# A change to a kernel

A Trainium2 kernel in raw Bass. Each change is traced through the code before it is run; then its result is given, and at the end why.

## The inputs

The reference program's inputs, by name, type and shape:

~~~text
x: float32 [128, 32, 128]
ctx_1024: float32 [128, 257, 128]
mask_BxS2_bk0: bool [128, 257]
mask_Bx1x1xS2_if1: int32 [128, 1, 1, 257]
L0_xattn_g1: float32 [128]
L0_xattn_b1: float32 [128]
L0_xattn_g2: float32 [128]
L0_xattn_b2: float32 [128]
L0_xattn_Wq: float32 [128, 1024]
L0_xattn_Wkv: float32 [128, 2048]
L0_xattn_Wout: float32 [1024, 128]
L0_attn_W_in: float32 [128, 128]
L0_attn_b_in: float32 [128]
L0_attn_W_gate: float32 [128, 128]
L0_attn_b_gate: float32 [128]
L0_attn_forget_lambda: float32 [128]
L0_ffn_w_gate: float32 [384, 128]
L0_ffn_w_up: float32 [384, 128]
L0_ffn_w_down: float32 [128, 384]
L1_xattn_W_q: float32 [128, 128]
L1_xattn_b_q: float32 [128]
L1_xattn_W_k: float32 [128, 128]
L1_xattn_b_k: float32 [128]
L1_xattn_W_v: float32 [128, 128]
L1_xattn_b_v: float32 [128]
L1_xattn_W_o: float32 [128, 128]
L1_xattn_b_o: float32 [128]
L1_attn_W_qkv: float32 [128, 384]
L1_attn_b_qkv: float32 [384]
L1_attn_W_proj: float32 [128, 128]
L1_attn_b_proj: float32 [128]
L1_ffn_gate_w: float32 [16, 128]
L1_ffn_w_gate_up: float32 [16, 128, 128]
L1_ffn_w_down: float32 [16, 64, 128]
L1_ffn_shared_w_gate: float32 [352, 128]
L1_ffn_shared_w_up: float32 [352, 128]
L1_ffn_shared_w_down: float32 [128, 352]
L1_ffn_shared_gate_w: float32 [1, 128]
~~~

## The kernel

This version passes the check below. Parts that the changes do not touch are left out, as marked.

~~~python
from contextlib import ExitStack
import numpy as np
import concourse.bass as bass
from concourse import mybir
F32 = mybir.dt.float32
BF16 = mybir.dt.bfloat16
F32R = mybir.dt.float32r
U8 = mybir.dt.uint8
I32 = mybir.dt.int32
ALU = mybir.AluOpType
ACT = mybir.ActivationFunctionType
AX = mybir.AxisListType
ds = bass.ds
P = 128
B, L, D = 128, 32, 128
N_CTX = 257
TOK = B * L
TILES = TOK // P
BPT = P // L
CH = 512
CHUNKS = TOK // CH
H = 16
DH0 = 64
DH1 = D // H
GROUPS = 4
# ... lines 26 to 35 stand in the diff
FB0 = FF0 // P
WBLK = 32
E_N, E_FF = 16, 64
PAIRS = E_N // 2
SH_FF = 352
SH_BLOCKS = [(0, 128), (128, 128), (256, 96)]
# ... lines 42 to 48 left out
def ln_stats(k, stack, name, extra=None):
# ... lines 50 to 57 left out
    with nc.Block() as block:
        @block.vector
        def _(dve):
# ... lines 61 to 63 left out
            first = int(extra is not None)
# ... lines 65 to 99 left out
def layer_norm_T(k, name, yT):
    nc = k.nc
    with ExitStack() as stack:
        mean, rstd = ln_stats(k, stack, name)
        z = stack.enter_context(nc.sbuf_tensor(f"{name}_z", [P, 2, 4, D], F32))
        bank = [stack.enter_context(nc.psum_tensor(f"{name}_ps{u}", [P, CH], F32)) for u in range(2)]
        z_ready, turned, copied = k.sem(f"{name}_z_ready"), k.sem(f"{name}_turned"), k.sem(f"{name}_copied")
        with nc.Block() as block:
# ... lines 108 to 119 left out
            def _(pe):
                pe.sem_inc(turned, 2)
                with pe.Fori(0, CHUNKS // 4) as g:
                    for i in range(4):
                        c, u = g * 4 + i, i % 2
                        pe.wait_ge(z_ready, c + 1)
                        pe.wait_ge(copied, c + 1)
                        for j in range(4):
                            last = nc.tensor.transpose(bank[u][:, j * P:(j + 1) * P], z[:, u, j, :], k.ident[:])
                        last.then_inc(turned, 1)
            @block.scalar
            def _(act):
                act.sem_inc(copied, 2)
                with act.Fori(0, CHUNKS // 4) as g:
                    for i in range(4):
                        c, u = g * 4 + i, i % 2
# ... lines 136 to 141 stand in the diff
    sb = lambda name, shape, dt=F32: keep.enter_context(nc.sbuf_tensor(name, shape, dt))
    k.x = sb("x", [P, TILES * D])
    k.stats = sb("stats", [P, TILES + 1, 6])
    k.ident = sb("ident", [P, P])
# ... lines 146 to 150 left out
    k.head_in_group4 = sb("head_in_group4", [P, BPT * HG])
    k.group_of_feature = sb("group_of_feature", [GROUPS, P])
    k.batch_in_tile = sb("batch_in_tile", [P, BPT])
# ... lines 154 to 158 left out
    k.bo, k.bproj = sb("bo", [P, D]), sb("bproj", [P, D])
    k.w_in, k.w_gate = sb("w_inT", [P, P]), sb("w_gateT", [P, P])
    k.wq1, k.wk1, k.wv1, k.wo1 = (sb(n, [P, P]) for n in ("wq1T", "wk1T", "wv1T", "wo1T"))
# ... lines 162 to 166 left out
    ROWS = 12
    k.cols = sb("cols", [P, ROWS])
    (k.b_in, k.b_gate, k.lam, k.bq1, k.bk1, k.bv1, k.bq2, k.bk2, k.bv2, k.g2c, k.b2c, k.shg) = (
        k.cols[:, j:j + 1] for j in range(ROWS))
    k.xattn0_weights = ExitStack()
    k.A, k.U = (k.xattn0_weights.enter_context(nc.sbuf_tensor(n, [P, H, P], F32)) for n in ("A", "U"))
    with ExitStack() as stack:
        tb = lambda name, shape, dt=F32: stack.enter_context(nc.sbuf_tensor(name, shape, dt))
        rows = tb("rows", [ROWS, D])
# ... lines 176 to 182 left out
        m0, m1 = tb("m0", [B, N_CTX], U8), tb("m1", [B, N_CTX], I32)
        m0b, m1b = tb("m0b", [B, N_CTX], BF16), tb("m1b", [B, N_CTX], BF16)
# ... lines 185 to 190 left out
        turned, copied = k.sem("weights_turned"), k.sem("weights_copied")
        stats_ready = k.sem("x_stats_ready")
        rows_ready, mask_ready, mask_stored = k.sem("shared_gate_row"), k.sem("mask_ready"), k.sem("mask_stored")
        first = [(wkv0[:], io["L0_xattn_Wkv"]), (wq0[:], io["L0_xattn_Wq"]),
                 (wout0[:], io["L0_xattn_Wout"].rearrange("(p r) d -> r p d", r=P))]
        loads = [
# ... lines 197 to 249 left out
        groups = turns + products + later_turns
# ... lines 251 to 256 left out
        with nc.Block() as block:
# ... lines 258 to 285 left out
            def _(dve):
# ... lines 287 to 290 left out
                    last.then_inc(stats_ready, 1)
                dve.wait_ge(stats_ready, TILES // 4)
# ... lines 293 to 299 stand in the diff
                    nc.vector.tensor_reduce(qs[:, j, 0, :], blocks(w[:]), AX.X, ALU.max, apply_absolute_value=True)\
                        .then_inc(quant, 1)
# ... lines 302 to 307 left out
                for j, w in enumerate((fg, fu, fd)):
                    nc.vector.tensor_tensor(flat(qt, j), blocks(w[:]), spread(qs[:, j, 1, :]), ALU.mult).then_inc(quant, 1)
# ... lines 310 to 312 left out
                for j, w in enumerate((fg, fu, fd)):
                    nc.vector.tensor_tensor(blocks(w[:]), flat(qt, j), spread(qs[:, j, 0, :]), ALU.mult).then_inc(quant_ready, 1)
# ... lines 315 to 347 left out
def wait(eng, sem, count):
    if not isinstance(count, int) or count > 0:
        eng.wait_ge(sem, count)
def wait_apart(k, eng, sem, count):
    eng.wait_ge(sem, count)
    eng.sem_inc(k.passed, 1)
def run_steps(eng, step, lead, lag=0):
    for s in range(-lead, 8):
        step(s // 8, s % 8)
    with eng.Fori(1, B // 8 - 1) as g:
        for j in range(8):
            step(g, j)
    for s in range(B - 8, B + lag):
        step(s // 8, s % 8)
def live(g, j, ahead, n=B):
    return not isinstance(g, int) or 0 <= 8 * g + j + ahead < n
def xattn0_inputs(k, io, stack):
    nc = k.nc
    k.latT = stack.enter_context(nc.sbuf_tensor("latT", [P, TOK], F32))
    k.tailT = stack.enter_context(nc.sbuf_tensor("tailT", [P, B], F32))
    with ExitStack() as st:
# ... lines 369 to 371 left out
        bank = [st.enter_context(nc.psum_tensor(f"lat_ps{u}", [P, CH], F32)) for u in range(2)]
        tail_ps = st.enter_context(nc.psum_tensor("lat_ps_tail", [P, P], F32))
        z2_ready, turned, copied = k.sem("lat_z2_ready"), k.sem("lat_turned"), k.sem("lat_copied")
        scaled, affine_ready, stored = k.sem("lat_scaled"), k.sem("lat_affine_ready"), [k.sem(f"lat_stored{u}") for u in range(2)]
        tail_z, tail_scaled, tail_turned, tail_stored = (k.sem(f"ctx_tail_{n}") for n in ("z", "scaled", "turned", "stored"))
# ... lines 377 to 445 left out
def xattn0(k, io):
    nc = k.nc
    with ExitStack() as stack:
        xattn0_inputs(k, io, stack)
        sb = lambda name, shape, dt=F32: stack.enter_context(nc.sbuf_tensor(name, shape, dt))
        psum = lambda name: stack.enter_context(nc.psum_tensor(name, [P, CH], F32))
        sem = k.sem
        raw = sb("a_raw", [P, 8, 2, D])
# ... lines 454 to 459 left out
        kept = sb("a_kept", [P, 2, BPT, N_CTX], BF16)
        bias = sb("a_bias", [P, 8, KEYS0])
# ... lines 462 to 464 left out
        prob = sb("a_prob", [P, 2, GROUPS, KEYS0])
        prob_tail = sb("a_prob_tail", [P, 2, 2, 2, HALF])
        rsum, rinv = sb("a_rsum", [P, 2, GROUPS]), sb("a_rinv", [P, 2, GROUPS])
        probT = sb("a_probT", [P, 3, CH])
        oT = sb("a_oT", [P, H, P])
        score_ps, turn_ps = [psum("a_score0"), psum("a_score1")], [psum("a_turn0"), psum("a_turn1")]
        out_ps = stack.enter_context(nc.psum_tensor("a_out", [P, 2, CH], F32))
        ctx_ps, q_ps = psum("a_ctx"), psum("a_q")
        proj_ps = ctx_ps[:, 2 * P:2 * P + D]
        raw_loaded = [sem(f"a_raw_loaded{j}") for j in range(8)]
        kept_loaded = [sem(f"a_kept_loaded{u}") for u in range(2)]
        tail_loaded = [sem(f"a_tail_loaded{u}") for u in range(2)]
        stats_ready, mv_ready, var_ready, rstd_ready = sem("a_stats_ready"), sem("a_mv_ready"), sem("a_var_ready"), sem("a_rstd_ready")
        z_ready, scaled, xn_ready = sem("a_z_ready"), sem("a_scaled"), sem("a_xn_ready")
        ctx_turned, xnT_hi, xnT_ready, keys_hi, keys_ready = (sem(f"a_{n}") for n in ("ctx_turned", "xnT_hi", "xnT_ready", "tile_keys_hi", "tile_keys_ready"))
        q_ready, q_hi, q_copied = sem("a_q_ready"), sem("a_q_hi"), sem("a_q_copied")
        scored, masked, exped, rinv_ready, prob_ready = (sem(f"a_{n}") for n in ("scored", "masked", "exped", "rinv_ready", "prob_ready"))
        turned, probT_ready = [sem(f"a_turned{n}") for n in range(3)], [sem(f"a_probT_ready{n}") for n in range(3)]
        out_ready, oT_ready, proj_ready, x_added = (sem(f"a_{n}") for n in ("out_ready", "oT_ready", "proj_ready", "x_added"))
        zeroed, tail_prob_ready = sem("a_zeroed"), sem("a_tail_prob_ready")
        x_stats_ready = sem("a_x_stats_ready")
        LEAD, LAG = 5, 1
        def tile_of(g, j, ahead=0):
            return g * 2 + (j + ahead) // 4
# ... lines 489 to 565 left out
                def mask(g, j, grp):
                    s, n, par = g * 8 + j, (j + 1) % 8, (j + 1) % 2
                    if n % 4 == 0 and grp == 0:
                        dve.wait_ge(keys_ready, tile_of(g, j, 1) + 1)
                    wait_apart(k, dve, scored, s * 4 + (5 + grp))
                    nc.vector.tensor_tensor_reduce(
                        out=neg[:, grp, :], in0=score_ps[grp % 2][:, 0:KEYS0], in1=bias[:, n, :], scale=-DH0 ** -0.5,
                        scalar=3.4e38, op0=ALU.add, op1=ALU.min, accum_out=nmax[:, par, grp:grp + 1]).then_inc(masked, 1)
# ... lines 574 to 635 left out
                def exp(g, j, grp):
                    s, par = g * 8 + j, (j + 1) % 2
                    act.wait_ge(masked, s * 4 + (5 + grp))
                    nc.scalar.activation(prob[:, par, grp, :], neg[:, grp, :], ACT.Exp, bias=nmax[:, par, grp:grp + 1],
                                         scale=-1.0, accum_out=rsum[:, par, grp:grp + 1]).then_inc(exped, 1)
# ... lines 641 to 682 left out
                def score(g, j, grp):
                    s, n, un, bn = g * 8 + j, (j + 1) % 8, (j + 1) // 4 % 2, (j + 1) % 4
                    if grp == 0:
                        pe.wait_ge(xnT_ready, s + 2)
                        if bn == 0:
                            pe.wait_ge(keys_ready, tile_of(g, j, 1) + 1)
                            pe.wait_ge(q_copied, tile_of(g, j, 1) * 4 + 4)
                    wait(pe, masked, s * 4 + (3 + grp))
                    for p, (a, c) in enumerate(PASSES):
                        last = nc.tensor.matmul(score_ps[grp % 2][:, 0:even(KEYS0)], qT[:, a, un, bn, 4 * grp:4 * grp + 4, :],
                                                xnT[:, c, n, :], start=(p == 0), stop=(p == len(PASSES) - 1))
                    last.then_inc(scored, 1)
# ... lines 695 to 771 left out
def rglru0(k, io):
    nc = k.nc
    with ExitStack() as stack:
        sb = lambda name, shape: stack.enter_context(nc.sbuf_tensor(name, shape, F32))
        psum = lambda name: stack.enter_context(nc.psum_tensor(name, [P, CH], F32))
        sem = k.sem
# ... lines 778 to 786 left out
        in_ps, rec_ps = [psum("r_in0"), psum("r_in1")], [psum("r_rec0"), psum("r_rec1")]
# ... lines 788 to 936 left out
        rows = st.enter_context(nc.sbuf_tensor(f"{name}_rows", [P, n, P], F32))
# ... lines 938 to 966 left out
def ffn0(k, io):
    nc = k.nc
    with ExitStack() as stack:
        sb = lambda name, shape: stack.enter_context(nc.sbuf_tensor(name, shape, F32))
        sem = k.sem
# ... lines 972 to 1163 left out
        down_ps, turn_ps = ([stack.enter_context(nc.psum_tensor(f"f_{n}{u}", [P, CH], F32)) for u in range(2)] for n in ("down", "turn"))
        x_stats_ready, o_scaled, o_quantised, down_done, down_copied, turned, added = (
            sem(f"f_{n}") for n in ("x_stats_ready", "o_scaled", "o_quantised", "down_done", "down_copied", "turned", "added"))
        with nc.Block() as block:
# ... lines 1168 to 1211 left out
            def _(pe):
# ... lines 1213 to 1219 left out
                with pe.Fori(0, CHUNKS // 2) as g:
# ... lines 1221 to 1223 left out
                    for u in range(2):
                        pe.wait_ge(down_copied, c + (u + 2))
                        pe.wait_ge(added, c + 1)
                        for j in range(4):
                            last = nc.tensor.transpose(turn_ps[u][:, j * P:(j + 1) * P], part[:, u, j * P:(j + 1) * P], k.ident[:])
                        last.then_inc(turned, 1)
def xattn1(k, io):
    nc = k.nc
    sem = k.sem
# ... lines 1233 to 1239 stand in the diff
            z = st.enter_context(nc.sbuf_tensor("b_ln_z", [P, 2, 4, D], F32))
            ln_ps = [st.enter_context(nc.psum_tensor(f"b_ln_ps{u}", [P, CH], F32)) for u in range(2)]
# ... lines 1242 to 1251 stand in the diff
                    sp.dma_start(tail[:], io["ctx_1024"][:, N_CTX - 1, :]).then_inc(tail_loaded, 16)
                    sp.wait_ge(v_copied, 1)
                    sp.dma_start(k.v_tail_dram, v_tail[:]).then_inc(v_stored, 16)
                    sp.wait_ge(v_stored, 16)
                @block.tensor
                def _(pe):
                    def queries(c):
                        pe.wait_ge(ln_copied, c + 1)
                        wait(pe, copied, c - 1)
                        nc.tensor.matmul(q_ps[c % 2][:], k.wq1[:], yT[:, c * CH:(c + 1) * CH], start=True, stop=True).then_inc(projected, 1)
                    for c in range(CHUNKS):
                        pe.wait_ge(z_ready, c + 1)
                        wait(pe, ln_copied, c - 1)
                        for j in range(4):
                            last = nc.tensor.transpose(ln_ps[c % 2][:, j * P:(j + 1) * P], z[:, c % 2, j, :], k.ident[:])
                        last.then_inc(ln_turned, 1)
                        if c > 0:
                            queries(c - 1)
# ... lines 1270 to 1277 stand in the diff
                    def queries(c):
                        act.wait_ge(projected, c + 1)
                        nc.scalar.activation(q_all[:, c * CH:(c + 1) * CH], q_ps[c % 2][:], ACT.Identity, bias=k.bq1).then_inc(copied, 1)
                    for c in range(CHUNKS):
                        act.wait_ge(ln_turned, c + 1)
                        nc.scalar.activation(yT[:, c * CH:(c + 1) * CH], ln_ps[c % 2][:], ACT.Copy).then_inc(ln_copied, 1)
                        if c > 0:
                            queries(c - 1)
                    queries(CHUNKS - 1)
# ... lines 1287 to 1292 stand in the diff
                            t = c * 4 + j
                            last = nc.vector.tensor_scalar(z[:, c % 2, j, :], k.x[:, t * D:(t + 1) * D], mean[:, t:t + 1],
                                                           rstd[:, t:t + 1], ALU.subtract, ALU.mult)
                        last.then_inc(z_ready, 1)
                    dve.wait_ge(tail_turned, 1)
# ... lines 1298 to 1339 stand in the diff
                def load_raw(g, j):
                    sp.dma_start(raw[:, j % 8], io["ctx_1024"][ds(g * 8 + j, 1), 0:2 * P, :].rearrange(
                        "b (t p) d -> p (b t) d", p=P)).then_inc(raw_loaded[j % 8], 16)
                def load_kept(t, u):
                    sp.dma_start(kept[:, u], k.keep1[ds(t * BPT, BPT), :].unsqueeze(0).broadcast_to([P, BPT, N_CTX]))\
                        .then_inc(kept_loaded[u], 16)
                def load_v_rows(t, u):
# ... lines 1347 to 1367 stand in the diff
                        wait(sp, last_ready, (t + 1) * BPT)
                        load_v_rows(t + 2, u)
                load_kept(0, 0)
                for j in range(3):
                    load_raw(0, j)
# ... lines 1373 to 1389 stand in the diff
                            pool.wait_ge(v_rows_loaded[(j + 1) // 4 % 2], (g + (j + 1) // 8 + 1) * 16)
                        pool.wait_ge(exped, s * 4 + 8)
                        wait(pool, out_ready, s)
                        nc.gpsimd.tensor_tensor(last_part[:, par].rearrange("p (g f) -> p g f", g=GROUPS),
                                                v_rows[:, (j + 1) // 4 % 2, n].rearrange("p (g f) -> p g f", g=GROUPS),
                                                prob[:, n, :, N_CTX - 1:N_CTX].broadcast_to([P, GROUPS, L]), ALU.mult).then_inc(last_ready, 1)
                        pool.wait_ge(rinv_ready, s + 2)
# ... lines 1397 to 1517 stand in the diff
                                                start=False, stop=(kt == 1), skip_group_check=True)
# ... lines 1519 to 1561 stand in the diff
def run_tiles(eng, step, lead, lag):
    for t in range(-lead, 4):
# ... lines 1564 to 1569 left out
def live_tile(g, u, ahead):
    return not isinstance(g, int) or 0 <= 4 * g + u + ahead < TILES
def attn1(k, io):
    nc = k.nc
    sem = k.sem
    POOL_HEADS = 12
    with ExitStack() as stack:
        sb = lambda name, shape, dt=F32: stack.enter_context(nc.sbuf_tensor(name, shape, dt))
        psum = lambda name: stack.enter_context(nc.psum_tensor(name, [P, CH], F32))
        mean, rstd = ln_stats(k, stack, "s_ln")
        z, y = sb("s_z", [P, 2, D]), sb("s_y", [P, 4, BPT, HG, L])
        q, keys = sb("s_q", [P, 2, P]), sb("s_keys", [P, 2, P])
# ... lines 1582 to 1585 left out
        probT, out, oT = sb("s_probT", [P, GROUPS, P]), sb("s_out", [P, 2, D]), sb("s_oT", [P, P])
        query_row, mask_row = sb("s_query_row", [L, P], BF16), sb("s_mask_row", [L, H, L], BF16)
        y_ps, qk_ps, v_ps, turn_ps, out_ps, proj_ps = (psum(f"s_{n}_ps") for n in ("y", "qk", "v", "turn", "out", "proj"))
        score_ps = [psum("s_score0"), psum("s_score1")]
        rows_ready, z_ready, y_turned, y_ready, qk_done, q_ready, keys_ready, spread_pool, spread_act, v_done, v_ready, biased = (
            sem(f"s_{n}") for n in ("rows_ready", "z_ready", "y_turned", "y_ready", "qk_done", "q_ready", "keys_ready", "spread_pool",
                                    "spread_act", "v_done", "v_ready", "biased"))
        scored, max_ready, shift_ready, exped, sum_ready, rinv_ready, turned, probT_ready = (
            sem(f"s_{n}") for n in ("scored", "max_ready", "shift_ready", "exped", "sum_ready", "rinv_ready", "turned", "probT_ready"))
        out_done, out_ready, out_turned, oT_ready, proj_done, x_added = (
            sem(f"s_{n}") for n in ("out_done", "out_ready", "out_turned", "oT_ready", "proj_done", "x_added"))
        x_stats_ready = sem("s_x_stats_ready")
        LEAD, LAG = 5, 2
        row_wide = lambda a, n: a.unsqueeze(2).broadcast_to([P, H, n])
        with nc.Block() as block:
            @block.gpsimd
            def _(pool):
                def step(g, u):
# ... lines 1604 to 1613 left out
                    if live_tile(g, u, 4):
                        xt = k.x[:, ds((t + 4) * D, D)]
# ... lines 1616 to 1619 left out
            def _(dve):
                def step(g, u):
# ... lines 1622 to 1630 left out
                    if live_tile(g, u, -2):
                        dve.wait_ge(proj_done, t - 1)
                        dve.wait_ge(biased, t - 1)
                        xt = k.x[:, ds((t - 2) * D, D)]
# ... lines 1635 to 1700 left out
            def _(pe):
                def step(g, u):
# ... lines 1703 to 1707 left out
                    if live_tile(g, u, 1):
# ... lines 1709 to 1713 left out
                        nc.tensor.matmul(score_ps[n][:], query_row[:], mask_row[:].rearrange("p h l -> p (h l)"), start=True, stop=False,
                                         skip_group_check=True)
                        for b in range(BPT):
                            rows = slice(b * L, (b + 1) * L)
# ... lines 1718 to 1759 left out
        last = nc.tensor.matmul(out, w(a), x(b), start=(start and n == 0), stop=(stop and n == len(PASSES) - 1))
    return last
def moe_routing(k, yT, y, share, sh_row, weights, loads):
    nc = k.nc
    sem = k.sem
    GRP = CH // P
    with ExitStack() as stack:
        sb = lambda name, shape, dt=F32: stack.enter_context(nc.sbuf_tensor(name, shape, dt))
        psum = lambda name: stack.enter_context(nc.psum_tensor(name, [P, CH], F32))
        logitT = sb("mr_logitT", [E_N, 2, CH])
        logits, rest, marked, first, second = (sb(f"mr_{n}", [P, TILES, E_N]) for n in ("logits", "rest", "marked", "first", "second"))
# ... lines 1771 to 1775 left out
        routed, copied, turned, gathered, y_hi, y_lo, loaded, w_hi, w_lo = (
            sem(f"mr_{n}") for n in ("routed", "copied", "turned", "gathered", "y_hi", "y_lo", "loaded", "w_hi", "w_lo"))
# ... lines 1778 to 1927 left out
def moe1(k, io):
    nc = k.nc
    sem = k.sem
    ITEMS = PAIRS + len(SH_BLOCKS)
    LAST = CHUNKS // 2
    with ExitStack() as stack:
        sb = lambda name, shape: stack.enter_context(nc.sbuf_tensor(name, shape, F32))
# ... lines 1935 to 1953 left out
        psum = lambda name: stack.enter_context(nc.psum_tensor(name, [P, CH], F32))
# ... lines 1955 to 1964 left out
        experts_copied, shared_taken, total_ready, turned, x_added = (
            sem(f"m_{n}") for n in ("experts_copied", "shared_taken", "total_ready", "turned", "x_added"))
        rows = lambda j: P if j < PAIRS else SH_BLOCKS[j - PAIRS][1]
# ... lines 1968 to 2120 left out
    def sem(name):
        k.in_use.append(nc.alloc_semaphore(name=name))
        return k.in_use[-1]
    k.sem = sem
# ... lines 2125 to 2164 left out
        step = 1
# ... lines 2166 to 2189 left out
~~~

## The check

Each version is built for the chip and then run in the instruction-level simulator with its race detector on. The run must end, and the outputs must be finite and agree with the reference within bounds. A version can fail by a data race, a semaphore race, a deadlock, NaN or inf, wrong values, a read of memory that it has not written, or a refusal by the build. The simulator fills memory that was never written with NaN and refuses most reads of bytes that still belong to an earlier tile. The race detector takes semaphore waits and drains, with what follows from them, as order. Queue order serves between TensorE's matmuls and transposes, except in the row-tile case below; on another engine it does not order a compute instruction's write after an earlier compute instruction's read, whatever the distance. It also counts as data races, when nothing orders them, two engines on one PSUM bank and 32-partition quadrant, reads included; two matmuls from different row tiles of one tiling mode into one bank and quadrant; and two Pool instructions in which different Q7 cores both read or both write the same 16 partitions, the cores being counted from each operand's start partition. A wait on an engine's compute instruction covers its earlier compute instructions. Most reads of SBUF or PSUM bytes last written under another tensor's name are refused, padding included.

## Change 1, to the kernel above

~~~diff
--- before.py
+++ after.py
@@ -26,10 +26,11 @@
 HG = H // GROUPS
 KEYS0 = N_CTX + L
 TAIL0 = L + 1
+N_BLOCKS = 2 * P // L
+KEY_STEP = P // L
 HALF = P // 2
 EPS = 1e-5
 NEG0 = 3e38
-NEG1 = 1e9
 RNE = 12582912.0
 QMAX = 32767.0
 FF0 = 384
@@ -136,6 +137,8 @@
                         act.wait_ge(turned, c + 3)
                         nc.scalar.activation(yT[:, ds(c * CH, CH)], bank[u][:], ACT.Copy).then_inc(copied, 1)
                 act.wait_ge(copied, CHUNKS + 2)
+def key_order(cols, kt):
+    return cols.rearrange("p (j t c) -> p t c j", j=KEY_STEP, t=2)[:, kt]
 def setup(k, io):
     nc = k.nc
     keep = k.keep
@@ -293,7 +296,10 @@
                 dve.wait_ge(loaded, 16 * len(by_sync))
                 dve.wait_ge(pool_loaded, 16 * len(by_pool))
                 nc.vector.tensor_copy(m0b[:], m0[:]).then_inc(mask_ready, 1)
-                nc.vector.tensor_scalar(m1b[:], m1[:], 0.0, None, ALU.not_equal).then_inc(mask_ready, 1)
+                for kt in range(2):
+                    nc.vector.tensor_scalar(key_order(m1b[:, 0:2 * P], kt), m1[:, kt * P:(kt + 1) * P].rearrange("b (c j) -> b c j", j=KEY_STEP),
+                                            0.0, None, ALU.not_equal)
+                nc.vector.tensor_scalar(m1b[:, 2 * P:N_CTX], m1[:, 2 * P:N_CTX], 0.0, None, ALU.not_equal).then_inc(mask_ready, 1)
                 blocks = lambda a: a.rearrange("p j (n e) -> p (j n) e", e=WBLK)
                 spread = lambda a: a.unsqueeze(2).broadcast_to([P, FB0 * D // WBLK, WBLK])
                 for j, w in enumerate((fg, fu, fd)):
@@ -1233,7 +1239,7 @@
     with ExitStack() as stack:
         sb = lambda name, shape, dt=F32: stack.enter_context(nc.sbuf_tensor(name, shape, dt))
         q_all = sb("b_q", [P, TOK])
-        tailT = sb("b_tailT", [P, B])
+        k_tail = sb("b_k_tail", [P, B])
         with ExitStack() as st:
             yT = st.enter_context(nc.sbuf_tensor("b_yT", [P, TOK], F32))
             mean, rstd = ln_stats(k, st, "b_ln")
@@ -1242,10 +1248,12 @@
             z_ready, ln_turned, ln_copied = sem("b_ln_z_ready"), sem("b_ln_turned"), sem("b_ln_copied")
             tail, v_tail = (st.enter_context(nc.sbuf_tensor(n, [B, D], F32)) for n in ("b_tail", "b_v_tail"))
             q_ps = [st.enter_context(nc.psum_tensor(f"b_q_ps{u}", [P, CH], F32)) for u in range(2)]
-            tail_ps, v_ps = (st.enter_context(nc.psum_tensor(n, [P, P], F32)) for n in ("b_tail_ps", "b_v_tail_ps"))
-            projected, copied, tail_loaded, tail_turned, tail_ready, v_done, v_copied, v_stored = (
+            tail_ps, v_ps, bv_ps = (st.enter_context(nc.psum_tensor(n, [P, P], F32)) for n in ("b_tail_ps", "b_v_tail_ps", "b_bv_ps"))
+            tailT = st.enter_context(nc.sbuf_tensor("b_tailT", [P, B], F32))
+            bv = st.enter_context(nc.sbuf_tensor("b_bv", [P, P], F32))
+            projected, copied, tail_loaded, tail_turned, tail_ready, v_done, v_copied, v_stored, bv_ready, bv_done, bo_ready, k_done, k_copied = (
                 sem(f"b_pre_{n}") for n in ("projected", "copied", "tail_loaded", "tail_turned", "tail_ready", "v_done",
-                                            "v_copied", "v_stored"))
+                                            "v_copied", "v_stored", "bv_ready", "bv_done", "bo_ready", "k_done", "k_copied"))
             with nc.Block() as block:
                 @block.sync
                 def _(sp):
@@ -1270,8 +1278,11 @@
                         if c == 4:
                             pe.wait_ge(tail_loaded, 16)
                             nc.tensor.transpose(tail_ps[:], tail[:], k.ident[:]).then_inc(tail_turned, 1)
+                            pe.wait_ge(bv_ready, 1)
+                            nc.tensor.matmul(bv_ps[:], bv[:], k.wo1[:], start=True, stop=True).then_inc(bv_done, 1)
                     pe.wait_ge(tail_ready, 1)
                     nc.tensor.matmul(v_ps[:], tailT[:], k.wv1[:], start=True, stop=True).then_inc(v_done, 1)
+                    nc.tensor.matmul(tail_ps[:], k.wk1[:], tailT[:], start=True, stop=True).then_inc(k_done, 1)
                     queries(CHUNKS - 1)
                 @block.scalar
                 def _(act):
@@ -1287,6 +1298,7 @@
                     act.wait_ge(copied, CHUNKS)
                 @block.vector
                 def _(dve):
+                    nc.vector.tensor_copy(bv[:], k.bv1.broadcast_to([P, P])).then_inc(bv_ready, 1)
                     for c in range(CHUNKS):
                         wait(dve, ln_turned, c - 1)
                         for j in range(4):
@@ -1298,42 +1310,48 @@
                     nc.vector.tensor_copy(tailT[:], tail_ps[:]).then_inc(tail_ready, 1)
                     dve.wait_ge(v_done, 1)
                     nc.vector.tensor_copy(v_tail[:], v_ps[:]).then_inc(v_copied, 1)
+                    dve.wait_ge(bv_done, 1)
+                    nc.vector.tensor_tensor(k.bo[:], bv_ps[:], k.bo[:], ALU.add).then_inc(bo_ready, 1)
+                    dve.wait_ge(k_done, 1)
+                    nc.vector.tensor_scalar(k_tail[:], tail_ps[:], k.bk1, None, ALU.add).then_inc(k_copied, 1)
+                    dve.wait_ge(bo_ready, 1)
+                    dve.wait_ge(k_copied, 1)
         raw = sb("b_raw", [P, 8, 2, D])
         W0, C0 = 0, P
-        turned_in = sb("b_turned_in", [P, 8, P + N_CTX])
+        turned_in = sb("b_turned_in", [P, 8, 3 * P])
         kept = sb("b_kept", [P, 2, BPT, N_CTX], BF16)
         bias = sb("b_bias", [P, 8, N_CTX])
         v_rows = sb("b_v_rows", [P, 2, BPT, D])
         qbd = sb("b_qbd", [P, 2, BPT, HG, L])
-        kT = sb("b_kT", [P, 4, N_CTX])
+        kT = sb("b_kT", [P, 8, N_CTX])
         v = sb("b_v", [P, 8, 2, D])
         neg = sb("b_neg", [P, 2, GROUPS, N_CTX])
         nmax = sb("b_nmax", [P, 2, GROUPS])
         prob = sb("b_prob", [P, 4, GROUPS, N_CTX])
         rsum, rinv = sb("b_rsum", [P, 4, GROUPS]), sb("b_rinv", [P, 4, GROUPS])
-        blocks, probT = sb("b_blocks", [P, 2, 4, 2, GROUPS, L]), sb("b_probT", [P, 2, 4, 2, GROUPS, L])
+        blocks, probT = sb("b_blocks", [P, 2, N_BLOCKS, GROUPS, L]), sb("b_probT", [P, 2, 4, 2, GROUPS, L])
         last_part = sb("b_last_part", [P, 2, D])
         weight = sb("b_weight", [P, 2, D])
-        own = sb("b_own", [P, BPT, HG, L])
-        oT_sum, oT = sb("b_oT_sum", [P, P]), sb("b_oT", [P, P])
+        own = sb("b_own", [P, 2, HG, BPT, L])
         psum = lambda name: stack.enter_context(nc.psum_tensor(name, [P, CH], F32))
         score_ps = [psum(f"b_score{g}") for g in range(GROUPS)]
         k_ps, v_ps = psum("b_k"), psum("b_v_ps")
         out_ps, in_ps = psum("b_out"), psum("b_in")
-        proj_ps = out_ps[:, P:2 * P]
+        proj_ps = score_ps[GROUPS - 1][:, 3 * P:4 * P]
         raw_loaded = [sem(f"b_raw_loaded{j}") for j in range(8)]
         kept_loaded, v_rows_loaded = ([sem(f"b_{n}_loaded{u}") for u in range(2)] for n in ("kept", "v_rows"))
         in_turned, in_copied, keys_ready, q_ready = sem("b_in_turned"), sem("b_in_copied"), sem("b_tile_keys_ready"), sem("b_q_ready")
         k_done, k_ready, v_done, v_ready = (sem(f"b_{n}") for n in ("k_done", "k_ready", "v_done", "v_ready"))
         scored, masked, exped, rinv_ready = (sem(f"b_{n}") for n in ("scored", "masked", "exped", "rinv_ready"))
         blocks_ready, probT_loaded = sem("b_blocks_ready"), [sem(f"b_probT_loaded{u}") for u in range(2)]
-        out_ready, weight_ready, last_ready, own_ready, sum_ready, oT_ready, proj_ready, x_added = (
-            sem(f"b_{n}") for n in ("out_ready", "weight_ready", "last_ready", "own_ready", "sum_ready", "oT_ready",
-                                    "proj_ready", "x_added"))
+        out_ready, weight_ready, last_ready, own_ready, proj_ready, x_added = (
+            sem(f"b_{n}") for n in ("out_ready", "weight_ready", "last_ready", "own_ready", "proj_ready", "x_added"))
         x_stats_ready, biased = sem("b_x_stats_ready"), sem("b_biased")
-        LEAD, LAG = 5, 2
+        LEAD, LAG, TURN = 5, 1, 2
         def tile_of(g, j, ahead=0):
             return g * 2 + (j + ahead) // 4
+        def probT_loads(g, j):
+            return (g * 4 + (j // 2 + 1)) * 64
         with nc.Block() as block:
             @block.sync
             def _(sp):
@@ -1347,21 +1365,20 @@
                     sp.dma_start(v_rows[:, u], k.v_tail_dram[ds(t * BPT, BPT), :].unsqueeze(0).broadcast_to([P, BPT, D]))\
                         .then_inc(v_rows_loaded[u], 16)
                 def spread_prob(g, j):
-                    s, n = g * 8 + j, (j + 1) % 2
-                    sp.wait_ge(blocks_ready, s + 2)
-                    wait(sp, out_ready, s)
+                    s, n = g * 8 + j, (j + TURN) % 2
+                    sp.wait_ge(blocks_ready, s + TURN + 1)
+                    wait(sp, out_ready, s + TURN - 1)
                     for i in range(4):
                         sp.dma_start(probT[:, n, i].rearrange("p t g l -> p (t g l)"),
-                                     blocks[i * L:(i + 1) * L, n].rearrange("c r t g l -> c r (t g l)")).then_inc(probT_loaded[n], 16)
+                                     blocks[i * L:(i + 1) * L, n].rearrange("c (r t) g l -> c r (t g l)", t=2)).then_inc(probT_loaded[n], 16)
                 def step(g, j):
                     s, t, u, b = g * 8 + j, tile_of(g, j), j // 4, j % 4
                     if live(g, j, 8):
                         wait(sp, in_turned, s + 1)
                         load_raw(g + 1, j)
-                    if live(g, j, 1):
+                    if live(g, j, TURN):
                         spread_prob(g, j)
-                    if b == 1 and live(g, j, 8):
-                        wait(sp, k_ready, (t + 1) * BPT)
+                    if b == 0 and live(g, j, 8):
                         wait(sp, keys_ready, t + 1)
                         load_kept(t + 2, u)
                     if b == 3 and live(g, j, 8):
@@ -1373,17 +1390,13 @@
                 run_steps(sp, step, LEAD)
             @block.gpsimd
             def _(pool):
+                def keys(t, u, loads):
+                    slots = slice(4 * u, 4 * u + 4)
+                    nc.gpsimd.tensor_copy(kT[:, slots, N_CTX - 1:N_CTX], k_tail[:, ds(t * BPT, BPT)].unsqueeze(2))
+                    wait_apart(k, pool, kept_loaded[u], loads * 16)
+                    nc.gpsimd.tensor_scalar(bias[:, slots, :], kept[:, u], NEG0, -NEG0, ALU.mult, ALU.add).then_inc(keys_ready, 1)
                 def step(g, j):
                     s, t, u, b = g * 8 + j, tile_of(g, j), j // 4, j % 4
-                    if b == 0 and live(g, j, 4):
-                        wait(pool, scored, t * BPT)
-                        nc.gpsimd.tensor_tensor(
-                            qbd[:, 1 - u], q_all[:, ds((t + 1) * P, P)].rearrange("p (b l) -> p b l", l=L).unsqueeze(2).broadcast_to([P, BPT, HG, L]),
-                            k.head_in_group4[:].rearrange("p (b h) -> p b h", h=HG).unsqueeze(3).broadcast_to([P, BPT, HG, L]),
-                            ALU.mult).then_inc(q_ready, 1)
-                    if b == 2 and live(g, j, 0):
-                        xt = k.x[:, ds(t * D, D)]
-                        nc.gpsimd.tensor_tensor(xt, xt, k.bo[:], ALU.add).then_inc(biased, 1)
                     if live(g, j, 1):
                         n, par = (j + 1) % 4, (j + 1) % 2
                         if n == 0:
@@ -1397,121 +1410,124 @@
                         nc.gpsimd.tensor_tensor(weight[:, par].rearrange("p (g f) -> p g f", g=GROUPS),
                                                 k.own_value[:].rearrange("p (g f) -> p g f", g=GROUPS),
                                                 rinv[:, n, :].unsqueeze(2).broadcast_to([P, GROUPS, L]), ALU.mult).then_inc(weight_ready, 1)
-                    if b == 3 and live(g, j, 8):
-                        slots = slice(4 * u, 4 * u + 4)
-                        wait(pool, k_done, (t + 1) * BPT)
-                        wait(pool, v_done, (t + 1) * BPT)
-                        nc.gpsimd.tensor_copy(turned_in[:, slots, C0 + N_CTX - 1:C0 + N_CTX], tailT[:, ds((t + 2) * BPT, BPT)].unsqueeze(2))
+                    if b == 0 and live(g, j, 4):
+                        wait(pool, scored, t * BPT)
+                        nc.gpsimd.tensor_tensor(
+                            qbd[:, 1 - u], q_all[:, ds((t + 1) * P, P)].rearrange("p (b l) -> p b l", l=L).unsqueeze(2).broadcast_to([P, BPT, HG, L]),
+                            k.head_in_group4[:].rearrange("p (b h) -> p b h", h=HG).unsqueeze(3).broadcast_to([P, BPT, HG, L]),
+                            ALU.mult).then_inc(q_ready, 1)
+                    if b == 2 and live(g, j, 6):
                         wait(pool, masked, (t + 1) * BPT * GROUPS)
-                        wait_apart(k, pool, kept_loaded[u], (g + 2) * 16)
-                        nc.gpsimd.tensor_scalar(bias[:, slots, :], kept[:, u], NEG1, -NEG1, ALU.mult, ALU.add).then_inc(keys_ready, 1)
-                run_steps(pool, step, LEAD)
+                        keys(t + 2, u, g + 2)
+                    if b == 2 and live(g, j, 0):
+                        xt = k.x[:, ds(t * D, D)]
+                        nc.gpsimd.tensor_tensor(xt, xt, k.bo[:], ALU.add).then_inc(biased, 1)
+                keys(0, 0, 1)
+                run_steps(pool, step, LEAD, LAG)
             @block.vector
             def _(dve):
                 def mask(g, j, grp):
-                    s, n, par = g * 8 + j, (j + 2) % 8, j % 2
+                    s, n, par = g * 8 + j, (j + 3) % 8, (j + 1) % 2
                     if grp == 0:
                         if n % 4 == 0:
-                            dve.wait_ge(keys_ready, tile_of(g, j, 2) + 1)
-                        wait_apart(k, dve, scored, s + 3)
+                            dve.wait_ge(keys_ready, tile_of(g, j, 3) + 1)
+                        wait_apart(k, dve, scored, s + 4)
+                    if grp == GROUPS - 1 and j % 4 == 0 and live(g, j, -1):
+                        wait_apart(k, dve, proj_ready, tile_of(g, j))
                     nc.vector.tensor_tensor_reduce(
                         out=neg[:, par, grp, :], in0=score_ps[grp][:, 0:N_CTX], in1=bias[:, n, :], scale=-DH1 ** -0.5,
                         scalar=3.4e38, op0=ALU.add, op1=ALU.min, accum_out=nmax[:, par, grp:grp + 1]).then_inc(masked, 1)
                 def turn_blocks(g, j):
-                    s, n = g * 8 + j, (j + 1) % 2
-                    dve.wait_ge(exped, s * 4 + 8)
-                    wait(dve, out_ready, s)
-                    for kt in range(2):
-                        last = nc.vector.transpose(blocks[:, n, :, kt].rearrange("p r g l -> p g r l"),
-                                                   prob[:, (j + 1) % 4, :, kt * P:(kt + 1) * P].rearrange("p g (c r) -> p g r c", r=4))
-                    last.then_inc(blocks_ready, 1)
+                    s, n = g * 8 + j, (j + TURN) % 2
+                    dve.wait_ge(exped, (s + TURN + 1) * 4)
+                    if live(g, j, TURN - 2):
+                        dve.wait_ge(probT_loaded[n], probT_loads(g, j + TURN - 2))
+                    nc.vector.transpose(blocks[:, n].rearrange("p r g l -> p g r l"),
+                                        prob[:, (j + TURN) % 4, :, 0:2 * P].rearrange("p g (r c) -> p g r c", c=L)).then_inc(blocks_ready, 1)
                 def step(g, j):
                     s, t, u, b = g * 8 + j, tile_of(g, j), j // 4, j % 4
-                    if live(g, j, 1):
-                        turn_blocks(g, j)
+                    if live(g, j, -1):
+                        dve.wait_ge(out_ready, s)
+                        dve.wait_ge(in_copied, s + 5)
+                        if b == 1:
+                            wait(dve, proj_ready, t - 1)
+                        nc.vector.tensor_tensor(own[:, (j - 1) // 4 % 2, :, (j - 1) % 4, :], out_ps[:, 0:P].rearrange("p (h l) -> p h l", l=L),
+                                                turned_in[:, (j + 4) % 8, W0:W0 + P].rearrange("p (h l) -> p h l", l=L),
+                                                ALU.mult).then_inc(own_ready, 1)
                     if live(g, j, 1):
                         n = (j + 1) % 4
                         dve.wait_ge(exped, s * 4 + 8)
                         wait(dve, weight_ready, s - 2)
                         nc.vector.reciprocal(rinv[:, n, :], rsum[:, n, :]).then_inc(rinv_ready, 1)
+                    if live(g, j, 3):
+                        for grp in range(GROUPS):
+                            mask(g, j, grp)
                     if b == 0 and live(g, j, -1):
-                        dve.wait_ge(own_ready, s)
-                        wait(dve, oT_ready, t - 1)
-                        nc.vector.tensor_reduce(oT_sum[:], own[:].rearrange("p b h l -> p b l h"), AX.X, ALU.add).then_inc(sum_ready, 1)
-                    if b == 2 and live(g, j, -4):
                         dve.wait_ge(biased, t)
                         dve.wait_ge(proj_ready, t)
                         xt = k.x[:, ds((t - 1) * D, D)]
                         nc.vector.tensor_tensor(xt, proj_ps, xt, ALU.add).then_inc(x_added, 1)
                         wait_apart(k, dve, x_added, t)
                         tile_stats(k, t - 1).then_inc(x_stats_ready, 1)
-                    if live(g, j, 2):
-                        mask(g, j, 0)
-                        mask(g, j, 1)
-                    if live(g, j, 3):
-                        n = (j + 3) % 4
-                        dve.wait_ge(k_done, s + 4)
-                        dve.wait_ge(kept_loaded[(j + 3) // 4 % 2], (g + (j + 3) // 8 + 1) * 16)
-                        nc.vector.scalar_tensor_tensor(kT[:, n, :], k_ps[:, 0:N_CTX], k.bk1, kept[:, (j + 3) // 4 % 2, n, :],
-                                                       ALU.add, ALU.mult).then_inc(k_ready, 1)
-                    if live(g, j, 2):
-                        mask(g, j, 2)
-                        mask(g, j, 3)
-                    if live(g, j, 0):
-                        dve.wait_ge(out_ready, s + 1)
-                        dve.wait_ge(in_copied, s + 5)
-                        if b == 0:
-                            wait(dve, sum_ready, t)
-                        nc.vector.tensor_tensor(own[:, b].rearrange("p h l -> p (h l)"), out_ps[:, 0:P], turned_in[:, (j + 4) % 8, W0:W0 + P],
-                                                ALU.mult).then_inc(own_ready, 1)
-                run_steps(dve, step, LEAD, LAG + 1)
+                    if live(g, j, TURN):
+                        turn_blocks(g, j)
+                run_steps(dve, step, LEAD, LAG)
                 dve.wait_ge(x_stats_ready, TILES)
             @block.scalar
             def _(act):
                 def exp(g, j, grp):
-                    s, n, par = g * 8 + j, (j + 2) % 4, j % 2
-                    act.wait_ge(masked, s * 4 + (9 + grp))
+                    s, n, par = g * 8 + j, (j + 3) % 4, (j + 1) % 2
+                    act.wait_ge(masked, s * 4 + (13 + grp))
                     nc.scalar.activation(prob[:, n, grp, :], neg[:, par, grp, :], ACT.Exp, bias=nmax[:, par, grp:grp + 1],
                                          scale=-1.0, accum_out=rsum[:, n, grp:grp + 1]).then_inc(exped, 1)
+                def exps(g, j, groups):
+                    if live(g, j, 3):
+                        s = g * 8 + j
+                        wait(act, last_ready, s)
+                        wait(act, rinv_ready, s)
+                        wait(act, blocks_ready, s)
+                        for grp in groups:
+                            exp(g, j, grp)
+                def copy_keys(g, j):
+                    if live(g, j, 4):
+                        act.wait_ge(k_done, g * 8 + j + 5)
+                        nc.scalar.activation(kT[:, (j + 4) % 8, 0:2 * P], k_ps[:, 0:2 * P], ACT.Identity, bias=k.bk1).then_inc(k_ready, 1)
+                def copy_values(g, j):
+                    if live(g, j, 4):
+                        act.wait_ge(v_done, g * 8 + j + 5)
+                        nc.scalar.activation(v[:, (j + 4) % 8], v_ps[:, 0:2 * P].rearrange("p (t d) -> p t d", d=D), ACT.Copy)\
+                            .then_inc(v_ready, 1)
                 def step(g, j):
                     s, t, u, b = g * 8 + j, tile_of(g, j), j // 4, j % 4
-                    if live(g, j, 4) or live(g, j, 0):
+                    if live(g, j, 5) or live(g, j, 0):
                         first = W0 if live(g, j, 0) else C0
-                        end = C0 + 2 * P if live(g, j, 4) else C0
-                        act.wait_ge(in_turned, s + 5)
-                        nc.scalar.activation(turned_in[:, (j + 4) % 8, first:end], in_ps[:, first:end], ACT.Copy).then_inc(in_copied, 1)
-                    if live(g, j, 2):
-                        wait(act, last_ready, s - 1)
-                        wait(act, rinv_ready, s - 1)
-                        exp(g, j, 0)
-                        exp(g, j, 1)
-                    if live(g, j, 3):
-                        act.wait_ge(v_done, s + 4)
-                        nc.scalar.activation(v[:, (j + 3) % 8], v_ps[:, 0:2 * P].rearrange("p (t d) -> p t d", d=D), ACT.Copy)\
-                            .then_inc(v_ready, 1)
-                    if live(g, j, 2):
-                        exp(g, j, 2)
-                        exp(g, j, 3)
-                    if b == 0 and live(g, j, -1):
-                        act.wait_ge(sum_ready, t)
-                        wait(act, proj_ready, t - 1)
-                        nc.scalar.activation(oT[:], oT_sum[:], ACT.Identity, bias=k.bv1).then_inc(oT_ready, 1)
+                        end = C0 + 2 * P if live(g, j, 5) else C0
+                        act.wait_ge(in_turned, s + 6)
+                        nc.scalar.activation(turned_in[:, (j + 5) % 8, first:end], in_ps[:, first:end], ACT.Copy).then_inc(in_copied, 1)
+                    exps(g, j, (0,))
+                    copy_keys(g, j)
+                    exps(g, j, (1,))
+                    copy_values(g, j)
+                    exps(g, j, (2, 3))
                 run_steps(act, step, LEAD, LAG)
             @block.tensor
             def _(pe):
                 def score(g, j):
-                    s, n, tile = g * 8 + j, (j + 2) % 4, (j + 2) // 4 % 2
-                    pe.wait_ge(k_ready, s + 3)
+                    s, n, tile = g * 8 + j, (j + 3) % 4, (j + 3) // 4 % 2
+                    pe.wait_ge(k_ready, s + 4)
                     if n == 0:
-                        pe.wait_ge(q_ready, tile_of(g, j, 2) + 1)
-                    wait(pe, masked, s * 4 + 8)
+                        pe.wait_ge(q_ready, tile_of(g, j, 3) + 1)
+                        pe.wait_ge(keys_ready, tile_of(g, j, 3) + 1)
+                    wait(pe, masked, (s + 3) * 4)
+                    if j % 4 == 1:
+                        wait(pe, x_added, tile_of(g, j))
                     for grp in range(GROUPS):
                         rows = slice(grp * 32, grp * 32 + 32)
-                        last = nc.tensor.matmul(score_ps[grp][:, 0:N_CTX], qbd[rows, tile, n], kT[rows, n, :], start=True, stop=True)
+                        last = nc.tensor.matmul(score_ps[grp][:, 0:N_CTX], qbd[rows, tile, n], kT[rows, (j + 3) % 8, :], start=True, stop=True)
                     last.then_inc(scored, 1)
                 def values(g, j, kt):
                     if kt == 0:
-                        pe.wait_ge(probT_loaded[j % 2], (g * 4 + (j // 2 + 1)) * 64)
+                        pe.wait_ge(probT_loaded[j % 2], probT_loads(g, j))
                     for grp in range(GROUPS):
                         rows = slice(grp * 32, grp * 32 + 32)
                         last = nc.tensor.matmul(out_ps[rows, 0:P], v[:, j, kt, rows], probT[:, j % 2, :, kt, grp, :],
@@ -1519,43 +1535,45 @@
                     return last
                 def step(g, j):
                     s, t, u, b = g * 8 + j, tile_of(g, j), j // 4, j % 4
-                    here, ahead = live(g, j, 0), live(g, j, 4)
+                    here, ahead = live(g, j, 0), live(g, j, 5)
+                    if live(g, j, 3):
+                        score(g, j)
+                    if b == 0 and live(g, j, -1):
+                        pe.wait_ge(own_ready, s)
+                        for h in range(HG):
+                            last = nc.tensor.matmul(proj_ps, own[:, 1 - u, h].rearrange("p b l -> p (b l)"), k.wo1[:],
+                                                    start=(h == 0), stop=(h == HG - 1))
+                        last.then_inc(proj_ready, 1)
                     if here or ahead:
-                        wait(pe, in_copied, s + 4)
+                        wait(pe, in_copied, s + 5)
+                        if ahead:
+                            n = (j + 5) % 8
+                            pe.wait_ge(raw_loaded[n], (g + (j + 5) // 8 + 1) * 16)
+                            for kt in range(2):
+                                last = nc.tensor.transpose(in_ps[:, C0 + kt * P:C0 + (kt + 1) * P], raw[:, n, kt, :], k.ident[:])
                         if here:
                             pe.wait_ge(weight_ready, s + 1)
                             last = nc.tensor.transpose(in_ps[:, W0:W0 + P], weight[:, j % 2], k.ident[:])
-                        if ahead:
-                            n = (j + 4) % 8
-                            pe.wait_ge(raw_loaded[n], (g + (j + 4) // 8 + 1) * 16)
-                            for kt in range(2):
-                                last = nc.tensor.transpose(in_ps[:, C0 + kt * P:C0 + (kt + 1) * P], raw[:, n, kt, :], k.ident[:])
                         last.then_inc(in_turned, 1)
-                    if live(g, j, 2):
-                        score(g, j)
-                    if live(g, j, 3):
-                        n = (j + 3) % 8
-                        pe.wait_ge(in_copied, s + 4)
-                        if n % 4 == 0:
-                            pe.wait_ge(keys_ready, tile_of(g, j, 3) + 1)
-                        wait(pe, k_ready, s + 3)
-                        nc.tensor.matmul(k_ps[:, 0:N_CTX], k.wk1[:], turned_in[:, n, C0:C0 + N_CTX], start=True, stop=True).then_inc(k_done, 1)
-                        wait(pe, v_ready, s + 3)
+                    if live(g, j, 4):
+                        n = (j + 4) % 8
+                        pe.wait_ge(in_copied, s + 5)
+                        wait(pe, k_ready, s + 4)
+                        nc.tensor.matmul(k_ps[:, 0:2 * P].rearrange("p (j t c) -> p t c j", j=KEY_STEP, t=2), k.wk1[:], turned_in[:, n, C0:C0 + 2 * P],
+                                         start=True, stop=True).then_inc(k_done, 1)
+                    if here:
+                        wait(pe, own_ready, s)
+                        pe.wait_ge(last_ready, s + 1)
+                        nc.tensor.matmul(out_ps[:, 0:P], last_part[:, j % 2], k.ident[:], is_transpose=True, start=True, stop=False,
+                                         skip_group_check=True)
+                    if live(g, j, 4):
+                        n = (j + 4) % 8
+                        wait(pe, v_ready, s + 4)
                         for kt in range(2):
                             last = nc.tensor.matmul(v_ps[:, kt * D:(kt + 1) * D], turned_in[:, n, C0 + kt * P:C0 + (kt + 1) * P], k.wv1[:],
                                                     start=True, stop=True)
                         last.then_inc(v_done, 1)
                     if here:
-                        wait(pe, own_ready, s)
-                    if b == 1 and live(g, j, -4):
-                        pe.wait_ge(oT_ready, t)
-                        nc.tensor.matmul(proj_ps, oT[:], k.wo1[:], start=True, stop=True, skip_group_check=True).then_inc(proj_ready, 1)
-                    if here:
-                        if b == 2 and live(g, j, -4):
-                            pe.wait_ge(x_added, t)
-                        pe.wait_ge(last_ready, s + 1)
-                        nc.tensor.matmul(out_ps[:, 0:P], last_part[:, j % 2], k.ident[:], is_transpose=True, start=True, stop=False,
-                                         skip_group_check=True)
                         values(g, j, 0)
                         values(g, j, 1).then_inc(out_ready, 1)
                 run_steps(pe, step, LEAD, LAG)
~~~

### Trace

1. Hunks, in order.
 - Constants: `N_BLOCKS = 8` and `KEY_STEP = 4` arrive; `NEG1` goes.
 - `key_order` gives a permuted view of 256 columns.
 - Setup: `m1b` is written in that order by three `tensor_scalar`s.
 - xattn1 pre-block: `k_tail`, `bv`, `bv_ps` and five semaphores are new; `tailT` becomes scoped; `k.bo` is updated.
 - Buffers: `turned_in` 3*P wide, `kT` 8 slots, `blocks` reshaped, `own` doubled, `oT` and `oT_sum` gone, `proj_ps` in the bank of `score_ps[3]`.
 - SP: spread runs 2 ahead, `load_kept` moves to b == 0.
 - Pool: `keys` helper, reordered step. DVE, ACT, PE: most of the schedule moved one step earlier.

2. Does the key permutation agree everywhere? Key kt*128+c*4+j goes to column j*64+kt*32+c in `m1b`. The `k_ps` output view `"p (j t c) -> p t c j"` is walked in order t, c, j while `turned_in` columns run t*128+c*4+j: the same map. `transpose` cuts prob into blocks r = 2j+kt of 32 columns, putting c on the partition within quadrant i. The DMA's `"c (r t) g l -> c r (t g l)"` sends (c, j) to probT partition c*4+j with t = kt. That is the partition of that key in `v[:, j, kt]`. Column 256 stays last in keep, kT and prob. The map is consistent.

3. Is masking still right without multiplying kT by kept? Bias is 0 or -3e38. The scale for DH1 = 8 is -0.354, so a masked entry becomes about 1.06e38, below 3.4e38. Exp of minus that gives 0. With every key masked, scores vanish in rounding and the row is uniform, as zeroed keys gave before. `mask` in xattn0 uses the same order of operands with `NEG0`. No overflow appears.

4. Does folding bv1 into bo keep the value? `bv` holds bv1 per feature partition in every column, so `bv_ps` = bv.T @ wo1 has bv1@wo1 in each row; it is added to `k.bo`. Before, `oT` added bv1 ahead of wo1. Equal. DVE has one PSUM input there. The new projection sums four matmuls over h of `own[:, 1-u, h]`, replacing the reduce over h.

5. Pre-block order. PE waits `bv_ready`, which is DVE's first instruction, so nothing cycles. The second write of `tail_ps` follows `pe.wait_ge(tail_ready, 1)`, after DVE's read; DVE then waits `k_done`. Both `bo_ready` and `k_copied` are awaited. PSUM is 2+2+3 = 7 tensors, and the main part has 4+2+2 = 8 banks.

6. Counts for item s+3. `copy_keys` at ACT step s gives `k_ready` s+5; score at PE step s wants s+4, from ACT step s-1. First score, s = -3: k_ready 1, from ACT step -4. Masked item s+3 ends at 4(s+3)+1+grp = 4s+13+grp, which `exp` waits for. `in_turned` and `in_copied` begin at s = -5 and stand at s+6 after step s; PE waits s+5, ACT s+6. For raw, SP waits s+1, made by PE step s-5, which read the slot of item s. At s = 127, `in_copied` 132 is ACT step 126.

7. Could values of item 127 read `v` too early? The last `wait(pe, v_ready, s + 4)` is at s = 123 and covers items to 126 only. At step 127 PE waits `in_copied` 132; that ACT instruction comes after `copy_values` of item 127 (ACT step 123), and a wait covers earlier instructions of the engine. Closed.

8. Buffer reuse.
 - `neg`/`nmax`, two slots: item s+3 replaces s+1; DVE's earlier `exped, s * 4 + 8` covers that exp.
 - `prob`, four slots: item s+3 replaces s-1; `last_ready` s, `rinv_ready` s and `blocks_ready` s cover its readers.
 - `blocks`: item s+2 replaces s; `probT_loaded[n]` at `probT_loads(g, j)`, 64 per item of that parity, covers the DMA. Item s+2's DMAs need `blocks_ready` s+3, so the two sets never share the semaphore in flight.
 - `probT`: `out_ready` s+1 covers item s.
 - `kT` column 256 and `bias`: tile t+2 waits `masked` 16(t+1), after all scores of tile t.
 - `own`: at b == 1 `proj_ready` t-1 covers tile t-2's use of the slot.

9. Bank 3 is the new shared one. At s = 4: PE scores item 7, first having waited `masked` 28, so DVE has left the bank. It then waits `own_ready` 4 and writes columns 384:512. Could DVE's mask of group 3 for item 7 overlap that write? It waits `proj_ready` 1 by `if grp == GROUPS - 1 and j % 4 == 0`. DVE then reads `proj_ps`; the next score, s = 5, waits `x_added` 1. At s = 128 there is no score, but `own_ready` 128 comes after all masks on DVE. Both matmul groups set start on their first matmul and no group straddles the other, so the clearing of the whole bank that the Trainium skill's PSUM page describes loses nothing. Score runs in 32-row tiles and the projection in the full 128 rows: not two row tiles of one mode.

10. Kept and tail. `keys(0, 0, 1)` serves tile 0; s = -2 serves tile 1 with loads 1; s = 2 tile 2 with 2; s = 118 tile 31. At s = 122, 122+6 = 128 is not live. SP loads tile 1 at s = -4 and tile 2 at s = 0 after `keys_ready` 1. Every key slot has column 256 before score, through PE's `keys_ready` wait at n == 0. `k_tail` is written in the earlier block.

11. Deadlock, step s. DVE's own needs PE and ACT step s-1. PE's score needs ACT and DVE step s-1; its projection needs own, DVE's first instruction. DVE's masks need PE's score and projection. ACT's exp needs those masks, `copy_keys` and `copy_values` need PE step s, which needs only Pool step s-1 and SP step s-2. Pool step s needs DVE's reciprocal, before the masks. DVE's transpose needs ACT step s-1. No cycle.

12. Operands and space. Pool touches SBUF only. The DVE transpose reads and writes fp32 SBUF in 32-wide blocks. `k_ps` output has three free dims within one bank; `values` already pairs operands of unequal rank. SBUF grows by 4112 (`kT`) + 2048 (`own`) - 1024 - 32 = 5104 bytes per partition; the total cannot be formed, as weight buffers are left out. Whether `NEG1` or `k.bo` is used in unseen lines is not shown.

13. Nothing traced fails. The riskiest access is the projection in the bank that DVE's mask reads, closed by `wait_apart(k, dve, proj_ready, tile_of(g, j))` and `wait(pe, x_added, tile_of(g, j))`. The forecast is a pass, with SBUF space and the strided matmul output as remaining doubts.

Verdict before the run: it passes the check (chance of passing: 82 in 100).

### Result

The version passed the check. It also gave the right result on a Trainium2 chip.

## Why change 1 passed

A near version failed with a data race:

~~~text
PsumBankConflict: PSUM bank conflict (core 0): Activation READ(b_in) and the earlier PE WRITE(b_in) both use PSUM bank 7, partitions 0-31, and nothing orders them: the earlier instruction is PE instruction #5465 and engine Activation is only synchronized with PE instructions through #5457.
Prior Instruction I-8876 :  PE Matmult out=[dt.float32@b_in_set+384:[[512, 128], [1, 128]]] in=[dt.float32@wo1T_set:[[128, 128], [1, 128]], dt.float32@b_own_set+384:[[1024, 128], [1, 128]]] start_tensor_calc=False stop_tensor_calc=True tile_size=(128, 128) tile_position=(0, 0)  update:S[b_proj_ready]++1
[cut]
~~~

From that version to this one (the hunks that bear on the fault; 3 others are left out):

~~~diff
--- before.py
+++ after.py
@@ -1338,5 +1338,5 @@
         k_ps, v_ps = psum("b_k"), psum("b_v_ps")
         out_ps, in_ps = psum("b_out"), psum("b_in")
-        proj_ps = in_ps[:, 3 * P:4 * P]
+        proj_ps = score_ps[GROUPS - 1][:, 3 * P:4 * P]
         raw_loaded = [sem(f"b_raw_loaded{j}") for j in range(8)]
         kept_loaded, v_rows_loaded = ([sem(f"b_{n}_loaded{u}") for u in range(2)] for n in ("kept", "v_rows"))
@@ -1433,4 +1433,6 @@
                             dve.wait_ge(keys_ready, tile_of(g, j, 3) + 1)
                         wait_apart(k, dve, scored, s + 4)
+                    if grp == GROUPS - 1 and j % 4 == 0 and live(g, j, -1):
+                        wait_apart(k, dve, proj_ready, tile_of(g, j))
                     nc.vector.tensor_tensor_reduce(
                         out=neg[:, par, grp, :], in0=score_ps[grp][:, 0:N_CTX], in1=bias[:, n, :], scale=-DH1 ** -0.5,
@@ -1517,4 +1520,6 @@
                         pe.wait_ge(keys_ready, tile_of(g, j, 3) + 1)
                     wait(pe, masked, (s + 3) * 4)
+                    if j % 4 == 1:
+                        wait(pe, x_added, tile_of(g, j))
                     for grp in range(GROUPS):
                         rows = slice(grp * 32, grp * 32 + 32)
@@ -1534,4 +1539,10 @@
                     if live(g, j, 3):
                         score(g, j)
+                    if b == 0 and live(g, j, -1):
+                        pe.wait_ge(own_ready, s)
+                        for h in range(HG):
+                            last = nc.tensor.matmul(proj_ps, own[:, 1 - u, h].rearrange("p b l -> p (b l)"), k.wo1[:],
+                                                    start=(h == 0), stop=(h == HG - 1))
+                        last.then_inc(proj_ready, 1)
                     if here or ahead:
                         wait(pe, in_copied, s + 5)
@@ -1563,11 +1574,4 @@
                                                     start=True, stop=True)
                         last.then_inc(v_done, 1)
-                    if b == 0 and live(g, j, -1):
-                        pe.wait_ge(own_ready, s)
-                        wait(pe, x_added, t - 1)
-                        for h in range(HG):
-                            last = nc.tensor.matmul(proj_ps, own[:, 1 - u, h].rearrange("p b l -> p (b l)"), k.wo1[:],
-                                                    start=(h == 0), stop=(h == HG - 1))
-                        last.then_inc(proj_ready, 1)
                     if here:
                         values(g, j, 0)
~~~

The easiest place to break was the new projection, because `proj_ps` shares a bank with other work. Here it is `score_ps[GROUPS - 1][:, 3 * P:4 * P]`, whose only other engine is DVE. PE writes it after `wait(pe, masked, (s + 3) * 4)`, so DVE's earlier mask reads are done. DVE's next group-3 mask waits `proj_ready`, and the next score waits `x_added`.

The near version had `in_ps[:, 3 * P:4 * P]`, projecting after `v_done`. The message names that write, `S[b_proj_ready]++`, against Activation's READ of `b_in`: likely the `turned_in` copy of the same step. ACT waits `in_turned`, which covers PE only through the transposes. In a steady step eight matmuls follow up to the last projection (k 1, `last_part` 1, values 2, projection 4), matching #5457 to #5465. PE's `in_copied` wait, s + 5, covers only the previous step's copy. The columns differ, but the rule, in the message and on the Trainium skill's PSUM page, is bank and 32-partition quadrant, reads included. ACT reads no score bank.

The trace in hindsight. The forecast was right. Step 9 decided it: `masked` 28, `own_ready` 4, `proj_ready` 1 and `x_added` 1 at s = 4 and 5 all recount. One step has a false word. Step 11: PE step s "needs only Pool step s-1 and SP step s-2". It also needs ACT step s-1 (`in_copied` s + 5, `k_ready` s + 4, `v_ready` s + 4), DVE step s-1 (`masked`) and DVE's `own` of step s. That `own` stands first in DVE's step, so no cycle results. The pass settles step 12's doubts: SBUF space (growth 4112 + 2048 - 1024 - 32 = 5104 bytes), the strided `k_ps` output, and unseen uses of `NEG1` and `k.bo`; step 12 rested on left-out lines for SBUF space and the unseen uses.

To carry over. When a matmul output is moved into spare columns of a PSUM bank, list every engine that reads or writes that bank in the same step, and check a wait in both directions for each, since disjoint columns do not separate two engines.
